# Graph attention layer followed by a top-two mixture-of-experts feed-forward block

A Trainium2 kernel in raw Bass, and a series of changes to it. Each change is traced through the code, then its result is given.

The kernel walks 4096 tokens in eight supertiles of 512, and for each supertile the Vector engine makes 32 masked attention chunks in a ring of four, which PE consumes and counts in `c_used`. The result of each supertile is then added to `x`, normalised by ACT into `xn2`, split into two F16 halves in `rows16`, transposed by PE and multiplied with the gate. Tokens of the first five supertiles are placed by expert into `sorted_x` by Pool's indirect DMAs and run as 27 tiles of 256 rows, while the last three supertiles run densely through all eight experts. Large buffers such as `gr`, `share3` and `x2` hold different tensors at different times. Each engine has its own instruction stream, and semaphores with counted waits order the accesses between engines, DMAs and instructions of one engine.

## The inputs

The reference program's inputs, by name, type and shape:

~~~text
x: float32 [4096, 128]
adj: int32 [4096, 4096]
L0_gnn_inlayer2: float32 [4096, 128]
L0_gnn_W: float32 [128, 128]
L0_gnn_b: float32 [128]
L0_gnn_w1: float32 [128]
L0_gnn_b1: float32 [1]
L0_gnn_w2: float32 [128]
L0_gnn_b2: float32 [1]
L0_ffn_gate_w: float32 [128, 8]
L0_ffn_gate_b: float32 [8]
L0_ffn_W1: float32 [8, 128, 256]
L0_ffn_b1: float32 [8, 256]
L0_ffn_W2: float32 [8, 256, 128]
L0_ffn_b2: float32 [8, 128]
~~~

## The kernel

This version passes the check below. Parts that the changes do not touch are left out, as marked.

~~~python
from contextlib import ExitStack
import concourse.bass as bass
from concourse import mybir
P = 128
ALU = mybir.AluOpType
ACT = mybir.ActivationFunctionType
F32 = mybir.dt.float32
F16 = mybir.dt.float16
U8 = mybir.dt.uint8
U32 = mybir.dt.uint32
I32 = mybir.dt.int32
AX_X = mybir.AxisListType.X
RMAX = bass.bass_isa.ReduceOp.max
SLOPE = 0.01
STEEP = 1.0 - SLOPE
LN_EPS = 1e-5
X_SCALE = 1024.0
W_SCALE = 256.0
C_SCALE = 64.0
ROUND = 2.0 ** 23
def gnn_moe_kernel(nc, x, adj, in2, gnn_w, gnn_b, gnn_w1, gnn_b1, gnn_w2, gnn_b2,
                   gate_w, gate_b, W1, b1, W2, b2, sorted_x, choice_y, out):
    N, D = x.shape
    E, _, H = W1.shape
    NK = N // P
    ST = 512
    NS = N // ST
    TS = ST // P
    Q = 4
    QJ = N // Q
    NB = QJ // P
    PR = 128
    NP = ST // PR
    PS_ = PR // 32
    SLOTS = 8
    STEPS = 8
    CR = 4
    FC = H // P
    LAG = 2
    RW = D + 4
    TW = 256
    TP = TW // P
    XR = 12
    YR = 12
    HR = 3
    HRD = 3
    GR = 3
    HEAD = 5
    GROUP = ((0, HEAD * TS), (HEAD * TS, HEAD * TS + TS), (HEAD * TS + TS, NK))
    NT = (2 * HEAD * ST + E * (TW - 1)) // TW
    STEPS_D = [(s, e) for s in range(HEAD, NS) for e in range(E)]
    ND = len(STEPS_D)
    ITEMS = [("dense", j) for j in range(E)] + [("tile", t) for t in range(NT)] + [("dense", j) for j in range(E, ND)]
    FIRST = E
    assert D == P and NS % 2 == 0 and FC == 2 and SLOTS == 2 * NP and TP == 2
    assert sorted_x.shape == (NT * TW, RW) and choice_y.shape == (2 * N + YR * TP * P, D)
    with ExitStack() as ctx:
        def sb(name, shape, dt=F32):
            return ctx.enter_context(nc.sbuf_tensor(name, shape, dt))
        def sem(name):
            return ctx.enter_context(nc.semaphore(name))
        bank = ctx.enter_context(nc.psum_tensor("bank", [P, 8, 512], F32))
# ... lines 63 to 65 left out
        Y = sb("Y", [P, NK, D])
# ... lines 67 to 145 left out
        def carve(words):
            at[0] += words
            return hid[:, at[0] - words:at[0]]
# ... lines 149 to 164 left out
        code = gr[:, 512:768].rearrange("p (n e) -> p n e", e=E)
        sel1 = gr[:, 768:1024].rearrange("p (n e) -> p n e", e=E)
        sel2 = gr[:, 1024:1280].rearrange("p (n e) -> p n e", e=E)
        sels = gr[:, 768:1280].rearrange("p (v n e) -> p v n e", v=2, e=E)
        rowv = gr[:, 1280:1280 + 6 * NK].rearrange("p (v n) -> p v n", v=6)
        sel16 = gr[:, 1472:1600].bitcast(F16).rearrange("p (n e) -> p n e", e=E)
        place = gr[:, 1600:1856].rearrange("p (n e) -> p n e", e=E)
        picked = gr[:, 1856:2368].rearrange("p (v n e) -> p v n e", v=2, e=E)
        slot = gr[:, 2368:2432].rearrange("p (v n) -> p v n", v=2)
        slot_i = gr[:, 2432:2496].bitcast(I32).rearrange("p (v n) -> p v n", v=2)
        share = rows[:, 0:HEAD * TS, D + 1:D + 3].rearrange("p n v -> p v n")
        tcount = gr[:, 2560:2568]
        tprod = gr[:, 2568:2632].rearrange("p (a b) -> p a b", a=E)
        tbase = gr[:, 2632:2640]
        tend = gr[:, 2640:2648]
        cw = gr[:, 2960:2960 + (NK - HEAD * TS) * E].rearrange("p (n e) -> p n e", e=E)
        tile_e = gr[0:1, 2900:2900 + NT]
        past = gr[0:1, 2648:2648 + NT * E].rearrange("p (t e) -> p t e", e=E)
        fill = share3[:, 0:YR * TP * RW].rearrange("p (n w) -> p n w", w=RW)
        xTd = [share3[:, w:w + ST].bitcast(F16).rearrange("p (v t) -> p v t", v=2) for w in (YR * TP * RW, 0, ST)]
        xT_of = lambda s: xT[:] if s < HEAD else xTd[s - HEAD]
        b2_raw = gr[0:1, 3072:3072 + E * D]
        b2_low = share3[0:1, YR * TP * RW:YR * TP * RW + E * D // 2].bitcast(F16)
        xin = in2_j
        in2T = x2[:, :, :].rearrange("p k d -> p (k d)")
        b_rep = c[:, 2, 2 * P:3 * P]
        small_in = sem("small_in")
        late_in = sem("late_in")
        in2_in = [sem(f"in2_in{i}") for i in range(2)]
        xj_in = [sem(f"xj_in{i}") for i in range(2)]
        xn_in = sem("xn_in")
        w_in = sem("w_in")
        adj_in = [sem(f"adj_in{i}") for i in range(2)]
        adj_part = [sem(f"adj_part{i}") for i in range(8)]
        pool_const = sem("pool_const")
# ... lines 200 to 206 left out
        b2_lo = sem("b2_lo")
        b2_split = sem("b2_split")
        ranks_const = sem("ranks_const")
        fill_made = sem("fill_made")
# ... lines 211 to 242 left out
        empty_ready = sem("empty_ready")
        mv2_ready = sem("mv2_ready")
        sd2_ready = sem("sd2_ready")
        rinv_ready = sem("rinv_ready")
        att_ready = sem("att_ready")
        xs_ready = sem("xs_ready")
        xn2_ready = sem("xn2_ready")
        xt_ready = sem("xt_ready")
        x2_kept = sem("x2_kept")
        nmr_ready = sem("nmr_ready")
        lgp_ready = sem("lgp_ready")
        lg_kept = sem("lg_kept")
        xld_ready = sem("xld_ready")
        xtok_ready = sem("xtok_ready")
        xtc_ready = sem("xtc_ready")
        lgd_ready = sem("lgd_ready")
        pr_ready = sem("pr_ready")
        sel_ready = sem("sel_ready")
        rank_ready = sem("rank_ready")
        slot_ready = sem("slot_ready")
        cw_ready = sem("cw_ready")
        expert_ready = sem("expert_ready")
        ids_moved = sem("ids_moved")
        sorted_in = [sem(f"sorted_in{v}") for v in range(2)]
        xt_in = [sem(f"xt_in{i}") for i in range(XR)]
# ... lines 268 to 285 left out
        out_done = sem("out_done")
        def need(eng, s, v):
            if not (isinstance(v, int) and v <= 0):
                eng.wait_ge(s, v)
        def by_chunk(t):
            return t.rearrange("(q b a e) d -> q a b e d", q=Q, b=NB, a=32, e=4)
# ... lines 292 to 296 left out
        ROWS = (1, 2, 5, 6, 7, 4)
        AHEAD = 8
        TURN = (0, 1, 2, 5)
        HB = (2, 4)
        TX = 5
        YB = (6, 1)
        HD = ((2, 3), (4, 0))
        CHOOSE = 12
        block = ctx.enter_context(nc.Block())
        @block.sync
        def _(sp):
            half = NK // 2
            sp.dma_start(W_sb[:], gnn_w).then_inc(small_in, 16)
            for v, src in enumerate((gnn_w1, gnn_w2)):
                sp.dma_start(w_col[:, v:v + 1], src.rearrange("(p a) -> p a", a=1)).then_inc(small_in, 16)
            for n in range(2):
                part = slice(n * half, (n + 1) * half)
                sp.dma_start(in2_j[:, part], by_k(in2)[:, part]).then_inc(in2_in[n], 16)
            sp.wait_ge(f1row_ready, NB)
            sp.dma_start(x2[:], x.rearrange("(n p) d -> p n d", p=P)).then_inc(xn_in, 16)
            sp.wait_ge(c_used, NK)
            sp.wait_ge(y_rows, NK + 1)
            sp.wait_ge(S_ready, 1)
            sp.wait_ge(adj_in[0], 64)
            sp.dma_start(w1raw, W1.rearrange("e d f -> d e f")).then_inc(w_in, 16)
            sp.dma_start(w2raw, W2.rearrange("e (c f) d -> f (e c) d", c=FC)).then_inc(w_in, 16)
            sp.dma_start(b2_raw, b2.rearrange("(a e) d -> a (e d)", a=1)).then_inc(b2_in, 16)
            sp.wait_ge(b2_lo, 1)
            sp.dma_start(b2hl[1:2], b2_low).then_inc(b2_split, 16)
            sp.wait_ge(fill_made, 1)
            sorted_p = sorted_x.rearrange("(n p) w -> p n w", p=P)
            for n0 in range(0, NT * TP, YR * TP):
                n1 = min(n0 + YR * TP, NT * TP)
                sp.dma_start(sorted_p[:, n0:n1], fill[:, 0:n1 - n0]).then_inc(filled, 16)
            def store_dense(s):
                sp.wait_ge(dadded, (s - HEAD + 1) * E)
                sp.dma_start(out_v[s], x2[:, s * TS:s * TS + TS, :]).then_inc(out_done, 16)
            for t in range(NT):
                if t == 0:
                    for s_in in sorted_in:
                        sp.wait_ge(s_in, 16 * HEAD * TS)
                    sp.wait_ge(turned, NS * NP)
                if t >= XR:
                    sp.wait_ge(y_out[(t - XR) % YR], 16 * TP * ((t - XR) // YR + 1))
                sp.dma_start(xt[:, t % XR].rearrange("p s w -> p (s w)"),
                             sorted_x[TW * t:TW * t + TW].rearrange("(p s) w -> p (s w)", s=TP)).then_inc(xt_in[t % XR], 16)
                if t == XR:
                    store_dense(HEAD)
            choice_v = choice_y[0:2 * N].rearrange("(v n t p) d -> n v p t d", v=2, t=TS, p=P)
            for t in range(NT - YR, NT):
                sp.wait_ge(y_out[t % YR], 16 * TP * (t // YR + 1))
            for s in range(HEAD):
                for v in range(2):
                    sp.dma_start(yin[:, s, v], choice_v[s, v]).then_inc(yin_in[s], 16)
            for s in range(HEAD):
                sp.wait_ge(out_added, s + 1)
                sp.dma_start(out_v[s], x2[:, s * TS:s * TS + TS, :]).then_inc(out_done, 16)
            for s in range(HEAD + 1, NS):
                store_dense(s)
            sp.wait_ge(out_done, 16 * NS)
        @block.gpsimd
        def _(pool):
# ... lines 359 to 376 left out
            pool.wait_ge(pool_step, 5)
            pool.tensor_scalar(upper[:], lower[:], -1.0, 1.0, ALU.mult, ALU.add).then_inc(pool_step, 1)
            def load_adj(s, par):
                need(pool, turned, (s - 1) * NP)
                for q in range(Q):
                    pool.dma_start(mask[32 * q:32 * q + 32, par * NP:par * NP + NP].rearrange("a p s j -> a (p s) j"),
                                   adj_v[s, q]).then_inc(adj_in[par], 16)
            for n in range(2):
                part = slice(n * NB // 2, (n + 1) * NB // 2)
                for q in range(Q):
                    pool.dma_start(dst_k(x_j, q)[:, part],
                                   by_chunk(x)[q].rearrange("a b e d -> a b (e d)")[:, part]).then_inc(xj_in[n], 16)
            for s in range(2):
                for p in range(NP):
# ... lines 391 to 396 left out
            def split(raw, hi, lo, done):
                n, splits[0] = splits[0], splits[0] + 1
                pool.tensor_scalar(raw, raw, W_SCALE, None, ALU.mult).then_inc(w_step, 1)
                pool.wait_ge(w_step, 2 * n + 1)
                pool.tensor_copy(hi, raw).then_inc(w_step, 1)
                pool.wait_ge(w_step, 2 * n + 2)
                pool.tensor_tensor(lo, raw, hi, ALU.subtract).then_inc(done, 1)
            pool.wait_ge(late_in, 16 * 5)
            split(gate_sb[:], gate_hl[:, 0:E], gate_hl[:, E:2 * E], gate_split)
# ... lines 406 to 409 left out
            pool.memset(scale16[:], C_SCALE)
            pool.memset(rows[:, :, D + 1:RW], 0.0)
            pool.wait_ge(pool_step, 8)
            pool.affine_select(out=before32[:], in_=before32[:], compare_op=ALU.is_ge, fill=0.0, base=-1,
                               pattern=[[1, P]], channel_multiplier=-1).then_inc(pool_step, 1)
            pool.affine_select(out=earlier[:], in_=earlier[:], compare_op=ALU.is_ge, fill=0.0, base=-1,
                               pattern=[[1, E], [-1, E]], channel_multiplier=0)
            pool.iota(row_id, [[P, NK]], base=0, channel_multiplier=1)
            pool.iota(tile_i[:], [[1, NT]], base=0, channel_multiplier=0).then_inc(pool_step, 1)
            pool.wait_ge(pool_step, 10)
            pool.tensor_copy(before16[:], before32[:])
            pool.tensor_copy(tile_no[:], tile_i[:]).then_inc(ranks_const, 1)
            load_adj(3, 1)
            def place_row(v, n):
                pool.indirect_dma_start(out=sorted_x, out_offset=bass.IndirectOffsetOnAxis(ap=slot_i[:, v, n:n + 1].bitcast(U32), axis=0),
                                        in_=rows[:, n], in_offset=None).then_inc(sorted_in[v], 16)
            def second_ids():
                n1 = GROUP[0][1]
                pool.wait_ge(sorted_in[0], 16 * n1)
                pool.tensor_scalar(row_id[:, 0:n1], row_id[:, 0:n1], float(N), None, ALU.add)
                pool.tensor_copy(share[:, 0], share[:, 1]).then_inc(ids_moved, 1)
                pool.wait_ge(ids_moved, 1)
            def place_choice(t):
                pool.wait_ge(y_done, t + 1)
                for i in range(TP):
                    pool.indirect_dma_start(out=choice_y, out_offset=bass.IndirectOffsetOnAxis(ap=xt_id[:, t % XR, i, D:D + 1].bitcast(U32), axis=0),
                                            in_=y_sb[:, t % YR, i], in_offset=None).then_inc(y_out[t % YR], 16)
            for s in range(4, NS):
                load_adj(s, s % 2)
                if s == 5:
                    pool.wait_ge(wsplit, 2)
                    pool.memset(fill, 0.0).then_inc(pool_step, 1)
                    pool.wait_ge(pool_step, 11)
                    pool.iota(fill[:, :, D].bitcast(I32), [[P, YR * TP]], base=2 * N, channel_multiplier=1).then_inc(fill_made, 1)
            pool.wait_ge(filled, 48)
            pool.wait_ge(slot_ready, 1)
            for n in range(HEAD * TS):
                place_row(0, n)
            second_ids()
            for n in range(HEAD * TS):
                place_row(1, n)
            pool.wait_ge(xs_ready, NS)
            pool.tensor_copy(x2[:, (NS - 1) * TS:NS * TS, :], xs[:]).then_inc(x2_kept, 1)
            for t in range(NT):
                place_choice(t)
            for s in range(HEAD):
                part = slice(s * TS, s * TS + TS)
                pool.wait_ge(yin_in[s], 32)
                pool.tensor_tensor(yin[:, s, 0], yin[:, s, 0], yin[:, s, 1], ALU.add).then_inc(first_added, 1)
                pool.wait_ge(first_added, s + 1)
                pool.tensor_tensor(x2[:, part], x2[:, part], yin[:, s, 0], ALU.add).then_inc(out_added, 1)
        @block.scalar
        def _(act):
            small = [                     (b_col[:], gnn_b.rearrange("(p a) -> p a", a=1)),
                     (gb12[:, 0:1], gnn_b1.rearrange("(p a) -> p a", a=1).partition_broadcast(P)),
                     (gb12[:, 1:2], gnn_b2.rearrange("(p a) -> p a", a=1).partition_broadcast(P)),
                     (gate_sb[:], gate_w), (gateb_sb[:], gate_b.rearrange("(a e) -> a e", a=1).partition_broadcast(P)),
                     (b1_sb[:], b1.rearrange("e (c f) -> (e c) f", c=FC)),
                     ]
            for n, (dst, src) in enumerate(small):
                if len(src.shape) == 3:
                    src = src.rearrange("p a e -> p (a e)")
                act.dma_start(dst, src).then_inc(small_in if n < 1 else late_in, 16)
            act.wait_ge(dve_const, 1)
            in2T_t = in2T.rearrange("d (b e q a1 a0) -> d a0 e q b a1", a0=8, e=4, q=Q, b=NB)
# ... lines 475 to 482 left out
            def normed(k0, k1):
                for k in range(k0, k1):
                    act.activation(xin[:, k], x_j[:, k], ACT.Identity, bias=nmrs[:, k:k + 1],
                                   scale=rs1[:, k:k + 1]).then_inc(xin_made, 1)
# ... lines 487 to 491 left out
            def g_part(b):
                act.wait_ge(f1row_ready, b + 1)
                act.activation(g_row[:, ST * b:ST * b + ST], bank[:, ROWS[b % len(ROWS)], :],
                               ACT.Exp, bias=bias_g[:], scale=STEEP).then_inc(grow_ready, 1)
            g_part(0)
            normed(NK // 2, NK)
            def post_a(s, par):
                act.wait_ge(c_used, s * NK + NK)
                act.activation(oT[:], bank[:, par, :], ACT.Copy).then_inc(oT_copied, 1)
            def post_b(s):
                act.wait_ge(xs_ready, s + 1)
                act.activation(x2[:, bass.ds(s * TS, TS), :], xs[:], ACT.Copy).then_inc(x2_kept, 1)
            def post_std(s):
                act.wait_ge(mv2_ready, s + 1)
                act.activation(sd2[:], mv2[:, :, 1], ACT.Sqrt, bias=eps2[:], scale=X_SCALE ** -2).then_inc(sd2_ready, 1)
            def post_c(s):
                if s < NS - 1:
                    act.wait_ge(x2_kept, s + 1)
                need(act, xld_ready, s)
                act.wait_ge(nmr_ready, s + 1)
                for t in range(TS):
                    ins = act.activation(xn2[:, t], xs[:, t], ACT.Identity, bias=nmr[:, t:t + 1], scale=rs2[:, t:t + 1])
                ins.then_inc(xn2_ready, 1)
                act.wait_ge(xn2_ready, s + 1)
                act.activation(rows16[:, s * TS:s * TS + TS, 0:D], xn2[:], ACT.Copy).then_inc(xtok_ready, 1)
            def post_d(s):
                act.wait_ge(xt_ready, s + 1)
                if s == HEAD:
                    act.wait_ge(b2_split, 16)
                if s == HEAD + 1:
                    act.wait_ge(filled, 48)
                act.activation(xT_of(s).rearrange("p v t -> p (v t)"), bank[:, 5, :].bitcast(F16), ACT.Copy).then_inc(xtc_ready, 1)
            def route_exp(r):
                n0, n1 = GROUP[r]
                act.wait_ge(lgd_ready, r + 1)
                act.activation(pr[:, n0:n1], lg[:, n0:n1], ACT.Exp).then_inc(pr_ready, 1)
            def supertile(s, first=False, last=False):
                par = s % 2
                for p in range(STEPS):
                    if first:
                        for k in range(AHEAD + 4 * p, min(AHEAD + 4 * p + 4, NK)):
                            act.activation(Y[:, k, 0:D - 1], x_j[:, k, 0:D - 1], ACT.Identity, bias=nmru[:, k:k + 1],
                                           scale=ru[:, k:k + 1]).then_inc(y_rows, 1)
                    if p == 0 and not first:
                        post_a(s - 1, 1 - par)
                    if p == 0 and s > HEAD:
                        route_exp(s - HEAD - 1)
                    if p == 2 and not first:
                        post_b(s - 1)
                    if p == 3 and not first:
# ... lines 542 to 560 left out
            def copy_x(t):
                act.wait_ge(turned_x, t + 1)
                need(act, h_ready, t - 1)
                act.activation(xtT[:, t % 2].rearrange("p v t -> p (v t)"), bank[:, TX, 0:TW].bitcast(F16),
                               ACT.Copy).then_inc(xtT_ready, 1)
            def gelu(t):
                act.wait_ge(h_ready, t + 1)
                need(act, hl_done, t - 1)
                for f in range(FC):
                    ins = act.activation(h[:, t % 2, f], bank[:, HB[(FIRST + t) % 2], TW * f:TW * f + TW], ACT.Gelu,
                                         bias=b1T[:, bass.ds(experts[t] * FC + f, 1)], scale=1.0 / (X_SCALE * W_SCALE))
                ins.then_inc(gelu_done, 1)
            def gelu_dense(j):
                e = STEPS_D[j][1]
                for f in range(FC):
                    act.wait_ge(dh_ready, FC * j + f + 1)
                    need(act, dlow_done, j + 1 - GR)
                    act.activation(hd[:, j % GR, f], bank[:, HD[ITEMS.index(("dense", j)) % 2][f], :], ACT.Gelu,
                                   bias=b1T[:, FC * e + f:FC * e + f + 1], scale=1.0 / (X_SCALE * W_SCALE)).then_inc(dgelu_done, 1)
            def high_dense(j):
                act.wait_ge(dgelu_done, FC * (j + 1))
                need(act, d2_done, j + 1 - HRD)
                act.activation(hdh[:, j % HRD], hd[:, j % GR], ACT.Copy, scale=C_SCALE).then_inc(dhigh_done, 1)
# ... lines 584 to 605 left out
        def _(dve):
            steps = [0, 0]
            def link(ins):
                steps[0] += 1
                ins.then_inc(dve_step, 1)
                dve.wait_ge(dve_step, steps[0])
# ... lines 612 to 626 left out
            def turn(n, p, par):
                if isinstance(n, int) and n == 0:
                    dve.wait_ge(adj_part[par * NP + p], 64)
                else:
                    dve.wait_ge(adj_in[par], 64 * n)
                dve.transpose(at32v[:, par, PS_ * p:PS_ * p + PS_, :].rearrange("p s w -> p (s w)"),
                              mask32[:, par * NP + p]).then_inc(turned, 1)
            def stats(k0, k1):
                for k in range(k0, k1):
                    ins = dve.bn_stats(st1[:, k], x_j[:, k])
                return ins
# ... lines 638 to 675 left out
            def row_chunk(k):
                dve.tensor_scalar(Y[:, k, 0:D - 1], x_j[:, k, 0:D - 1], mv1[:, k, 0:1], ru[:, k:k + 1],
                                  ALU.subtract, ALU.mult).then_inc(y_rows, 1)
            for k in range(AHEAD):
                row_chunk(k)
            turn(0, 3, 0)
            POST = 3
            def post_0(s):
                dve.wait_ge(oT_copied, s + 1)
                dve.tensor_scalar(empty[:], oT[:], 0.0, None, ALU.is_equal).then_inc(empty_ready, 1)
            def post_a(s):
                dve.wait_ge(n_ready, s + 1)
                dve.reciprocal(rinv[:].rearrange("p (b t) -> p b t", b=2), sums[:, :, :, D]).then_inc(rinv_ready, 1)
            def post_sum(s):
                dve.wait_ge(rinv_ready, s + 1)
                for t in range(TS):
                    own = x2[:, s * TS + t] if isinstance(s, int) else x2[:, bass.ds(s * TS + t, 1), :].squeeze(1)
                    ins = dve.scalar_tensor_tensor(xs[:, t], sums[:, t // 2, t % 2, 0:D], rinv[:, t:t + 1],
                                                   own, ALU.mult, ALU.add)
                ins.then_inc(xs_ready, 1)
            def post_b(s, n):
                if n == 0:
                    dve.wait_ge(xs_ready, s + 1)
                    for t in range(TS):
                        ins = dve.bn_stats(st2[:, t], xs[:, t])
                    ins.then_inc(post_step, 1)
                if n == 1:
                    for t in range(TS):
                        ins = dve.bn_aggr(mv2[:, t], st2[:, t])
                    ins.then_inc(mv2_ready, 1)
                if n == 2:
                    dve.wait_ge(sd2_ready, s + 1)
                    dve.reciprocal(rs2[:], sd2[:]).then_inc(post_step, 1)
                if n == 3:
                    dve.scalar_tensor_tensor(nmr[:], mv2[:, :, 0], -1.0, rs2[:], ALU.mult, ALU.mult).then_inc(nmr_ready, 1)
            def post_c(s):
                part = slice(s * TS, s * TS + TS)
                dve.wait_ge(xtok_ready, s + 1)
                dve.tensor_tensor(rows16[:, part, D:2 * D], xn2[:], rows16[:, part, 0:D], ALU.subtract).then_inc(xld_ready, 1)
            def post_d(s):
                halves = bank[:, 7, 0:2 * TS * E].rearrange("p (t v e) -> p t v e", v=2, e=E)
                dve.wait_ge(lgp_ready, s + 1)
                dve.scalar_tensor_tensor(lgl[:], halves[:, :, 1], 1.0 / (X_SCALE * W_SCALE),
                                         gateb_sb[:].unsqueeze(1).to_broadcast([P, TS, E]),
                                         ALU.mult, ALU.add).then_inc(post_step, 1)
                dve.wait_ge(post_step, s * POST + POST)
                dve.scalar_tensor_tensor(lg[:, s * TS:s * TS + TS, :], halves[:, :, 0], 1.0 / (X_SCALE * W_SCALE),
                                         lgl[:], ALU.mult, ALU.add).then_inc(lg_kept, 1)
            def route_a(r):
                n0, n1 = GROUP[r]
                dve.wait_ge(lg_kept, n1 // TS)
                L = lg[:, n0:n1, :]
                link(dve.tensor_reduce(rowv[:, 0, n0:n1], L, AX_X, ALU.max))
                tt(L, L, rowv[:, 0, n0:n1].unsqueeze(2).to_broadcast([P, n1 - n0, E]), ALU.subtract).then_inc(lgd_ready, 1)
            def route_b(r):
                n0, n1 = GROUP[r]
# ... lines 732 to 735 left out
                def mark(ins):
                    steps[0] += 1
                    ins.then_inc(dve_step, 1)
                    return steps[0]
# ... lines 740 to 764 left out
                if r > 0:
# ... lines 766 to 771 left out
                    dve.wait_ge(dve_step, done)
                    dve.scalar_tensor_tensor(cw[:, n0 - HEAD * TS:n1 - HEAD * TS], Pr, 1.0 / (C_SCALE * W_SCALE), tok(0), ALU.mult, ALU.mult).then_inc(cw_ready, 1)
                    return
                tt(sel16[:, n0:n1, :], s1, s2, ALU.add).then_inc(sel_ready, 1)
                done = mark(dve.reciprocal(row(0), row(1)))
                yield
# ... lines 778 to 806 left out
                dve.tensor_scalar(slot_i[:, :, n0:n1], slot[:, :, n0:n1], 0.0, None,
                                  ALU.add).then_inc(slot_ready, 1)
                dve.wait_ge(ranks_const, 1)
                done = mark(tt(past[:], tile_no[:].unsqueeze(2).to_broadcast([1, NT, E]),
# ... lines 811 to 816 left out
                dve.tensor_scalar(expert[:], tile_e, float(E - 1), None,
                                  ALU.min).then_inc(expert_ready, 1)
            BN = (12, 13, 17, 18)
            TURNS = (15, 20, 24, 28)
            routers = [route_b(r) for r in range(3)]
            def supertile(s, first=False, last=False):
                par = s % 2
                for k in range(NK):
                    if k == 0:
                        dve.wait_ge(turned, (s + 1) * NP)
                    if k == 0:
                        dve.wait_ge(grow_ready, 1 if first else NB)
                    need(dve, c_used, s * NK + k - CR + 1)
                    if not first and k in (BN[1], BN[3]):
                        dve.wait_ge(post_step, (s - 1) * POST + (1 if k == BN[1] else 2))
                    if s == HEAD + 1 and (4 <= k < 10 or k >= 13):
                        next(routers[0], None)
                    dve.scalar_tensor_tensor(
                        c[:, k % CR].rearrange("p (s i) -> p s i", i=32),
                        g_row[:, s * ST:s * ST + ST].rearrange("p (s i) -> p s i", i=32), r_col[:, k:k + 1],
                        at[:, par, :, k // 4, k % 4, :], ALU.max, ALU.min).then_inc(c_ready, 1)
                    if s == 1 and k == 2:
                        mean_rows()
                    if k in TURNS and not last:
                        turn((s + 1) // 2, TURNS.index(k), 1 - par)
                    if not first and k == 5:
                        post_0(s - 1)
                    if not first and k == 8:
                        post_a(s - 1)
                    if not first and k == 10:
                        dve.wait_ge(xn_in, 16)
                        need(dve, x2_kept, s - 1)
                        post_sum(s - 1)
                    if not first and k in BN:
                        post_b(s - 1, BN.index(k))
                    if not first and k == 23:
                        post_c(s - 1)
                    if not first and k == 30:
                        post_d(s - 1)
                    if s == 2 and 16 <= k < 24:
                        v, q = (k - 16) // 4, k % 4
                        if v == 0:
                            raw, hi, lo = (w.rearrange("p a b -> p (a b)")[:, 512 * q:512 * q + 512] for w in (w1raw, w1h[:], w1l[:]))
                        else:
                            raw, hi, lo = (w[:, 4 * q:4 * q + 4] for w in (w2raw, w2hl[:, :, 0, :], w2hl[:, :, 1, :]))
                        dve.wait_ge(whi_made, v + 1)
                        ins = dve.scalar_tensor_tensor(lo, raw, W_SCALE, hi, ALU.mult, ALU.subtract)
                        if k % 4 == 3:
                            ins.then_inc(wsplit, 1)
                    if s == 2 and k == 26:
                        dve.wait_ge(b2_hi, 1)
                        dve.wait_ge(wsplit, 2)
                        dve.scalar_tensor_tensor(b2_low, b2_raw, W_SCALE, b2hl[0:1], ALU.mult, ALU.subtract).then_inc(b2_lo, 1)
                    if s == HEAD + 1 and k == 0:
                        route_a(0)
                    if s == HEAD + 1 and (3 <= k < 10 or k >= 13):
                        next(routers[0], None)
                    if last and k == 0:
                        route_a(1)
                    if last and k >= 5:
                        next(routers[1], None)
            def mean_rows():
                dve.wait_ge(S_ready, 1)
                dve.wait_ge(pool_const, 1)
                link(dve.tensor_reduce(all_rows[:], bank[:, 3, :].rearrange("p (e d) -> p d e", d=D), AX_X, ALU.add))
                link(dve.tensor_scalar(all_rows[:], all_rows[:], ident[:, D - 1:D], None, ALU.mult))
                link(dve.tensor_copy(all_h[:, 0:D], all_rows[:]))
                dve.tensor_tensor(all_l[:, 0:D], all_rows[:], all_h[:, 0:D], ALU.subtract).then_inc(all_ready, 1)
            for s in range(NS):
                supertile(s, first=(s == 0), last=(s == NS - 1))
            def high(t):
                dve.wait_ge(gelu_done, t + 1)
                need(dve, ffn2_done, t + 1 - HR)
                dve.tensor_scalar(hh[:, t % HR], h[:, t % 2], C_SCALE, None, ALU.mult).then_inc(hh_done, 1)
            def low(t):
                dve.wait_ge(hh_done, t + 1)
                dve.scalar_tensor_tensor(hl[:, t % HR], h[:, t % 2], C_SCALE, hh[:, t % HR], ALU.mult,
                                         ALU.subtract).then_inc(hl_done, 1)
            def evict(t):
                dve.wait_ge(ffn2_done, t + 1)
                need(dve, y_out[t % YR], 16 * TP * (t // YR))
                for i in range(TP):
                    ins = dve.tensor_scalar(y_sb[:, t % YR, i], bank[:, YB[(FIRST + t) % 2], D * i:D * i + D],
                                            xt[:, t % XR, i, D + 1:D + 2], None, ALU.mult)
                ins.then_inc(y_done, 1)
            def low_dense(j):
                dve.wait_ge(dhigh_done, j + 1)
                dve.scalar_tensor_tensor(hdl[:, j % HRD], hd[:, j % GR], C_SCALE, hdh[:, j % HRD], ALU.mult,
                                         ALU.subtract).then_inc(dlow_done, 1)
            def add_dense(j):
                s, e = STEPS_D[j]
                dve.wait_ge(d2_done, j + 1)
                need(dve, dadded, j)
                if j % E == 0:
                    dve.wait_ge(cw_ready, 1 if j == 0 else 2)
                    dve.wait_ge(x2_kept, s + 1)
                for i in range(TS):
                    n = s * TS + i
                    ins = dve.scalar_tensor_tensor(x2[:, n], bank[:, YB[ITEMS.index(("dense", j)) % 2], D * i:D * i + D],
                                                   cw[:, n - HEAD * TS, e:e + 1], x2[:, n], ALU.mult, ALU.add)
                ins.then_inc(dadded, 1)
            def finish(item):
                if item[0] == "tile":
                    evict(item[1])
                else:
                    add_dense(item[1])
            post_0(NS - 1)
            for i, (kind, m) in enumerate(ITEMS):
                if i == 1:
                    post_a(NS - 1)
                    post_sum(NS - 1)
                    post_b(NS - 1, 0)
                if i > 0 and ITEMS[i - 1][0] == "dense":
                    low_dense(ITEMS[i - 1][1])
                if i == 1:
                    dve.wait_ge(post_step, (NS - 1) * POST + 1)
                    post_b(NS - 1, 1)
                if kind == "tile":
                    high(m)
                if i >= LAG:
                    finish(ITEMS[i - LAG])
                if kind == "tile":
                    low(m)
                if i == 3:
                    post_b(NS - 1, 2)
                    dve.wait_ge(post_step, (NS - 1) * POST + 2)
                    post_b(NS - 1, 3)
                if i == 4:
                    post_c(NS - 1)
                if i == 8:
                    post_d(NS - 1)
                if i == CHOOSE:
                    route_a(2)
                if i > CHOOSE:
                    next(routers[2], None)
            low_dense(ND - 1)
            for item in ITEMS[-LAG:]:
                finish(item)
        @block.tensor
        def _(pe):
            mm = pe.matmul
            pe.wait_ge(brep_done, 1)
            mm(bank[:, 4, 0:2], W_sb[:], w_col[:], start=True, stop=True)
            mm(bank[:, 4, 2:4], b_rep, w_col[:], start=True, stop=True).then_inc(gc_done, 1)
            pe.wait_ge(pool_const, 1)
            def turn_in2(b):
                pe.wait_ge(in2_in[b // (NB // 2)], 16)
                need(pe, in2t_act, b - 3)
                for e in range(4):
                    ins = pe.transpose(bank[:, TURN[b % 4], P * e:P * e + P], in2_j[:, 4 * b + e], ident[:])
                ins.then_inc(in2t_ready, 1)
            in2T_i = in2T.rearrange("d (b e q a) -> d q b a e", b=NB, e=4, q=Q)
            def f_cols(k):
                return mm(bank[:, 4, 32 + 2 * k:34 + 2 * k], in2T[:, P * k:P * k + P], G12[:, 0:2],
                          start=True, stop=True)
# ... lines 972 to 980 left out
            def f1_row(b):
                need(pe, grow_ready, b - len(ROWS) + 1)
                if b == ROWS.index(4):
                    pe.wait_ge(pmax_ready, 1)
                mm(bank[:, ROWS[b % len(ROWS)], :], G12[:, 0:1].to_broadcast([P, P]), in2T_i[:, b // 2, b % 2 * 4:b % 2 * 4 + 4],
                   start=True, stop=True).then_inc(f1row_ready, 1)
            for b in range(len(ROWS)):
                f1_row(b)
            def row_sum(n):
                pe.wait_ge(xin_made, 4 * n + 4)
                return mm(bank[:, 3, :], ones[:], xin[:, 4 * n:4 * n + 4].rearrange("p k d -> p (k d)"),
                          start=(n == 0), stop=(n == NK // 4 - 1))
            def post_a(s):
                pe.wait_ge(all_ready, 1)
                pe.wait_ge(oT_copied, s + 1)
                for t in range(TS):
                    mm(sums[:, t // 2, t % 2, 0:D + 1], oT[:, P * t:P * t + P], back[:, 0:D + 1], start=True, stop=False)
                    if t == 0:
                        pe.wait_ge(empty_ready, s + 1)
                    mm(sums[:, t // 2, t % 2, 0:D + 1], empty[:, P * t:P * t + P], all_h[:], start=False, stop=False)
                    ins = mm(sums[:, t // 2, t % 2, 0:D + 1], empty[:, P * t:P * t + P], all_l[:], start=False, stop=True)
                ins.then_inc(n_ready, 1)
            def post_b(s):
                pe.wait_ge(xld_ready, s + 1)
                dst = bank[:, 5, :].bitcast(F16)
                for v in range(2):
                    for t in range(TS):
                        col = v * ST + P * t
                        ins = pe.transpose(dst[:, col:col + P], rows16[:, s * TS + t, v * D:v * D + D], ident16[:])
                ins.then_inc(xt_ready, 1)
            def post_c(s):
                pe.wait_ge(gate_split, 1)
                pe.wait_ge(xtc_ready, s + 1)
                for t in range(TS):
                    dst = bank[:, 7, 2 * E * t:2 * E * t + 2 * E]
                    mm(dst, xT_of(s)[:, 0, P * t:P * t + P], gate_hl[:], start=True, stop=False)
                    ins = mm(dst[:, 0:E], xT_of(s)[:, 1, P * t:P * t + P], gate_hl[:, 0:E], start=False, stop=True)
                ins.then_inc(lgp_ready, 1)
            def rank():
                n0, g = 0, HEAD * TS
                pe.wait_ge(ranks_const, 1)
                pe.wait_ge(sel_ready, 1)
# ... lines 1023 to 1029 left out
                ins.then_inc(rank_ready, 1)
            def supertile(s, first=False, last=False):
                par = s % 2
                for k in range(NK):
# ... lines 1034 to 1054 left out
            for s in range(NS):
                supertile(s, first=(s == 0), last=(s == NS - 1))
            pe.wait_ge(wsplit, 2)
            pe.wait_ge(b2_split, 16)
            pe.wait_ge(b2_hi, 1)
            experts = []
            def turn_x(t):
                pe.wait_ge(xt_in[t % XR], 16 * (t // XR + 1))
                if t == 0:
                    pe.wait_ge(xtc_ready, NS)
                need(pe, xtT_ready, t)
                dst = bank[:, TX, 0:TW].bitcast(F16)
                for v in range(2):
                    for i in range(TP):
                        col = v * TW + P * i
                        ins = pe.transpose(dst[:, col:col + P], xt16[:, t % XR, i, v * D:v * D + D], ident16[:])
                ins.then_inc(turned_x, 1)
            w1h_, w1l_, w2_, b2_ = (w.rearrange("p a b -> p (a b)") for w in
                                    (w1h[:], w1l[:], w2hl[:].rearrange("p c v d -> p c (v d)"), b2hl[:].unsqueeze(1)))
            def gelu_of(item):
                if item[0] == "tile":
                    pe.wait_ge(gelu_done, item[1] + 1)
                else:
                    pe.wait_ge(dgelu_done, FC * (item[1] + 1))
            def added(item):
                if item[0] == "tile":
                    pe.wait_ge(y_done, item[1] + 1)
                else:
                    pe.wait_ge(dadded, item[1] + 1)
# ... lines 1084 to 1112 left out
            def ffn1_dense(i, j):
                s, e = STEPS_D[j]
                if i >= 2:
                    gelu_of(ITEMS[i - 2])
                for f in range(FC):
                    wh, wl = w1h[:, e, P * f:P * f + P], w1l[:, e, P * f:P * f + P]
                    dst, x = bank[:, HD[i % 2][f], :], xT_of(s)
                    mm(dst, wh, x[:, 0], start=True, stop=False)
                    mm(dst, wh, x[:, 1], start=False, stop=False)
                    mm(dst, wl, x[:, 0], start=False, stop=True).then_inc(dh_ready, 1)
# ... lines 1123 to 1140 left out
            def second(i):
                kind, m = ITEMS[i]
                if kind == "tile":
                    ffn2(i, m)
                else:
                    ffn2_dense(i, m)
# ... lines 1147 to 1167 left out
_INS = ["x", "adj", "L0_gnn_inlayer2", "L0_gnn_W", "L0_gnn_b", "L0_gnn_w1", "L0_gnn_b1", "L0_gnn_w2", "L0_gnn_b2",
        "L0_ffn_gate_w", "L0_ffn_gate_b", "L0_ffn_W1", "L0_ffn_b1", "L0_ffn_W2", "L0_ffn_b2"]
def kernel(**inputs):
# ... lines 1171 to 1175 left out
    for name in _INS:
        a = np.ascontiguousarray(inputs[name])
        arrays[f"in_{name}"] = a
        args.append(nc.dram_tensor(f"in_{name}", a.shape, mybir.dt.from_np(a.dtype), kind="ExternalInput").ap())
    n, d = inputs["x"].shape
    sorted_x = nc.dram_tensor("sorted_x", (27 * 256, d + 4), F32, kind="Internal").ap()
    choice_y = nc.dram_tensor("choice_y", (2 * n + 24 * P, d), F32, kind="Internal").ap()
    out = nc.dram_tensor("out", inputs["x"].shape, F32, kind="ExternalOutput").ap()
# ... lines 1184 to 1187 left out
~~~

## The check

Each version is built for the chip and then run in the instruction-level simulator with its race detector on. The run must end, and the outputs must be finite and agree with the reference within bounds. A version can fail by a data race (a PSUM bank conflict among them), a semaphore race, a deadlock, NaN or inf, wrong values, a read of memory that it has not written, or a refusal by the build. The simulator fills memory that was never written with NaN and refuses most reads of bytes that still belong to an earlier tile.

## Change 1, to the kernel above

~~~diff
--- before.py
+++ after.py
@@ -184,7 +184,7 @@
         xTd = [share3[:, w:w + ST].bitcast(F16).rearrange("p (v t) -> p v t", v=2) for w in (YR * TP * RW, 0, ST)]
         xT_of = lambda s: xT[:] if s < HEAD else xTd[s - HEAD]
         b2_raw = gr[0:1, 3072:3072 + E * D]
-        b2_low = share3[0:1, YR * TP * RW:YR * TP * RW + E * D // 2].bitcast(F16)
+        b2_low = gr[0:1, 2048:2048 + E * D // 2].bitcast(F16)
         xin = in2_j
         in2T = x2[:, :, :].rearrange("p k d -> p (k d)")
         b_rep = c[:, 2, 2 * P:3 * P]
@@ -252,6 +252,7 @@
         nmr_ready = sem("nmr_ready")
         lgp_ready = sem("lgp_ready")
         lg_kept = sem("lg_kept")
+        xlp_ready = sem("xlp_ready")
         xld_ready = sem("xld_ready")
         xtok_ready = sem("xtok_ready")
         xtc_ready = sem("xtc_ready")
@@ -420,6 +421,10 @@
             pool.tensor_copy(before16[:], before32[:])
             pool.tensor_copy(tile_no[:], tile_i[:]).then_inc(ranks_const, 1)
             load_adj(3, 1)
+            def low_rows(s):
+                pool.wait_ge(xtok_ready, s + 1)
+                pool.tensor_tensor(rows16[:, s * TS:s * TS + TS, D:2 * D], xn2[:], rows16[:, s * TS:s * TS + TS, 0:D],
+                                   ALU.subtract).then_inc(xlp_ready, 1)
             def place_row(v, n):
                 pool.indirect_dma_start(out=sorted_x, out_offset=bass.IndirectOffsetOnAxis(ap=slot_i[:, v, n:n + 1].bitcast(U32), axis=0),
                                         in_=rows[:, n], in_offset=None).then_inc(sorted_in[v], 16)
@@ -435,12 +440,15 @@
                     pool.indirect_dma_start(out=choice_y, out_offset=bass.IndirectOffsetOnAxis(ap=xt_id[:, t % XR, i, D:D + 1].bitcast(U32), axis=0),
                                             in_=y_sb[:, t % YR, i], in_offset=None).then_inc(y_out[t % YR], 16)
             for s in range(4, NS):
+                low_rows(s - 4)
                 load_adj(s, s % 2)
                 if s == 5:
                     pool.wait_ge(wsplit, 2)
                     pool.memset(fill, 0.0).then_inc(pool_step, 1)
                     pool.wait_ge(pool_step, 11)
                     pool.iota(fill[:, :, D].bitcast(I32), [[P, YR * TP]], base=2 * N, channel_multiplier=1).then_inc(fill_made, 1)
+            low_rows(4)
+            low_rows(5)
             pool.wait_ge(filled, 48)
             pool.wait_ge(slot_ready, 1)
             for n in range(HEAD * TS):
@@ -507,7 +515,8 @@
             def post_c(s):
                 if s < NS - 1:
                     act.wait_ge(x2_kept, s + 1)
-                need(act, xld_ready, s)
+                need(act, xlp_ready, min(s, HEAD + 1))
+                need(act, xld_ready, s - HEAD - 1)
                 act.wait_ge(nmr_ready, s + 1)
                 for t in range(TS):
                     ins = act.activation(xn2[:, t], xs[:, t], ACT.Identity, bias=nmr[:, t:t + 1], scale=rs2[:, t:t + 1])
@@ -516,8 +525,6 @@
                 act.activation(rows16[:, s * TS:s * TS + TS, 0:D], xn2[:], ACT.Copy).then_inc(xtok_ready, 1)
             def post_d(s):
                 act.wait_ge(xt_ready, s + 1)
-                if s == HEAD:
-                    act.wait_ge(b2_split, 16)
                 if s == HEAD + 1:
                     act.wait_ge(filled, 48)
                 act.activation(xT_of(s).rearrange("p v t -> p (v t)"), bank[:, 5, :].bitcast(F16), ACT.Copy).then_inc(xtc_ready, 1)
@@ -849,7 +856,7 @@
                         post_sum(s - 1)
                     if not first and k in BN:
                         post_b(s - 1, BN.index(k))
-                    if not first and k == 23:
+                    if last and k == 23:
                         post_c(s - 1)
                     if not first and k == 30:
                         post_d(s - 1)
@@ -863,9 +870,8 @@
                         ins = dve.scalar_tensor_tensor(lo, raw, W_SCALE, hi, ALU.mult, ALU.subtract)
                         if k % 4 == 3:
                             ins.then_inc(wsplit, 1)
-                    if s == 2 and k == 26:
+                    if s == 2 and k == 24:
                         dve.wait_ge(b2_hi, 1)
-                        dve.wait_ge(wsplit, 2)
                         dve.scalar_tensor_tensor(b2_low, b2_raw, W_SCALE, b2hl[0:1], ALU.mult, ALU.subtract).then_inc(b2_lo, 1)
                     if s == HEAD + 1 and k == 0:
                         route_a(0)
@@ -1001,7 +1007,10 @@
                     ins = mm(sums[:, t // 2, t % 2, 0:D + 1], empty[:, P * t:P * t + P], all_l[:], start=False, stop=True)
                 ins.then_inc(n_ready, 1)
             def post_b(s):
-                pe.wait_ge(xld_ready, s + 1)
+                if s < HEAD + 1:
+                    pe.wait_ge(xlp_ready, s + 1)
+                else:
+                    pe.wait_ge(xld_ready, s - HEAD)
                 dst = bank[:, 5, :].bitcast(F16)
                 for v in range(2):
                     for t in range(TS):
~~~

The change gives the subtraction that fills the low half of `rows16` to Pool's `low_rows` for six supertiles, moves `b2_low` from `share3` to `gr`, and drops the waits tied to its old place. Two things are to be checked: whether the DMA into `b2hl[1:2]` has read `b2_low` before `route_b` writes `picked` and `slot`, and whether `xlp_ready` and `xld_ready` order every `xn2` reuse.

`b2_low` now takes words 2048 to 2559 of `gr` on partition 0, since 1024 F16 values fill 512 words. `picked` is words 1856 to 2367, and its second half starts at word 2112. SP reads `b2_low` in `sp.dma_start(b2hl[1:2], b2_low).then_inc(b2_split, 16)`. The Trainium skill's page on DMA says that only the full completion count shows a transfer to be done.

With ACT's wait removed, `pe.wait_ge(b2_split, 16)` is what remains, behind PE's loop over eight supertiles. `route_b(0)` advances in the Vector engine's supertile 6, before that engine has made the chunks of supertile 7 that PE's loop consumes, so PE's wait cannot stand before it. Its write of `picked`, in the lines left out, and its printed write of `slot_i`, words 2432 to 2495, meet bytes that the DMA may still be reading: a data race.

`xlp_ready` reaches 6 from `low_rows` and `xld_ready` reaches 2 from `post_c(6)` and `post_c(7)`. For supertile 7 ACT asks for 6 and 1, which covers every earlier reader of `xn2`.

Verdict: it fails with a data race.

Result: the version failed with a data race.

~~~text
RaceCondition: Single-core race (core 0)
WRITE(share1) without proper synchronization with prior op READ(share1) that updates b2_split to 16, but this WRITE only waited on b2_split >= 0. The prior op is SDMA packets on HWDGE queue of SP (qSPDynamicHW) engines 0,1,2,3,4,5,6,7,8,9,10,11,12,13,14,15 (#8 on engine 0).
Prior Instruction I-67 :  SP DMACopy wait:S[b2_lo]>=1 out=[dt.float16@b2hl_set+1024:[[1024, 1], [64, 16], [1, 64]]] in=[dt.float16@share1_set+4096:[[8192, 1], [64, 16], [1, 64]]] queue=qSPDynamicHW mode=Copy oob_is_err=True cce_op=AluOpType.bypass single_packet=False ant_dge_precooked=False  update:S[b2_split]+=16
[cut]
~~~

## Change 2, to the kernel above

This one passes the check and is taken as given; a later change starts from it.

~~~diff
--- before.py
+++ after.py
@@ -920,6 +920,12 @@
                     evict(item[1])
                 else:
                     add_dense(item[1])
+            def add_choices(s):
+                part = slice(s * TS, s * TS + TS)
+                dve.wait_ge(yin_in[s], 32)
+                dve.tensor_tensor(x2[:, part], x2[:, part], yin[:, s, 0], ALU.add).then_inc(first_added, 1)
+                dve.wait_ge(first_added, s + 1)
+                dve.tensor_tensor(x2[:, part], x2[:, part], yin[:, s, 1], ALU.add).then_inc(out_added, 1)
             post_0(NS - 1)
             for i, (kind, m) in enumerate(ITEMS):
                 if i == 1:
~~~

## Change 3, to the kernel above

~~~diff
--- before.py
+++ after.py
@@ -252,6 +252,7 @@
         nmr_ready = sem("nmr_ready")
         lgp_ready = sem("lgp_ready")
         lg_kept = sem("lg_kept")
+        xlp_ready = sem("xlp_ready")
         xld_ready = sem("xld_ready")
         xtok_ready = sem("xtok_ready")
         xtc_ready = sem("xtc_ready")
@@ -420,6 +421,10 @@
             pool.tensor_copy(before16[:], before32[:])
             pool.tensor_copy(tile_no[:], tile_i[:]).then_inc(ranks_const, 1)
             load_adj(3, 1)
+            def low_rows(s):
+                pool.wait_ge(xtok_ready, s + 1)
+                pool.tensor_tensor(rows16[:, s * TS:s * TS + TS, D:2 * D], xn2[:], rows16[:, s * TS:s * TS + TS, 0:D],
+                                   ALU.subtract).then_inc(xlp_ready, 1)
             def place_row(v, n):
                 pool.indirect_dma_start(out=sorted_x, out_offset=bass.IndirectOffsetOnAxis(ap=slot_i[:, v, n:n + 1].bitcast(U32), axis=0),
                                         in_=rows[:, n], in_offset=None).then_inc(sorted_in[v], 16)
@@ -435,12 +440,15 @@
                     pool.indirect_dma_start(out=choice_y, out_offset=bass.IndirectOffsetOnAxis(ap=xt_id[:, t % XR, i, D:D + 1].bitcast(U32), axis=0),
                                             in_=y_sb[:, t % YR, i], in_offset=None).then_inc(y_out[t % YR], 16)
             for s in range(4, NS):
+                low_rows(s - 4)
                 load_adj(s, s % 2)
                 if s == 5:
                     pool.wait_ge(wsplit, 2)
                     pool.memset(fill, 0.0).then_inc(pool_step, 1)
                     pool.wait_ge(pool_step, 11)
                     pool.iota(fill[:, :, D].bitcast(I32), [[P, YR * TP]], base=2 * N, channel_multiplier=1).then_inc(fill_made, 1)
+            low_rows(4)
+            low_rows(5)
             pool.wait_ge(filled, 48)
             pool.wait_ge(slot_ready, 1)
             for n in range(HEAD * TS):
@@ -507,7 +515,8 @@
             def post_c(s):
                 if s < NS - 1:
                     act.wait_ge(x2_kept, s + 1)
-                need(act, xld_ready, s)
+                need(act, xlp_ready, min(s, HEAD + 1))
+                need(act, xld_ready, s - HEAD - 1)
                 act.wait_ge(nmr_ready, s + 1)
                 for t in range(TS):
                     ins = act.activation(xn2[:, t], xs[:, t], ACT.Identity, bias=nmr[:, t:t + 1], scale=rs2[:, t:t + 1])
@@ -849,7 +858,7 @@
                         post_sum(s - 1)
                     if not first and k in BN:
                         post_b(s - 1, BN.index(k))
-                    if not first and k == 23:
+                    if last and k == 23:
                         post_c(s - 1)
                     if not first and k == 30:
                         post_d(s - 1)
@@ -1001,7 +1010,10 @@
                     ins = mm(sums[:, t // 2, t % 2, 0:D + 1], empty[:, P * t:P * t + P], all_l[:], start=False, stop=True)
                 ins.then_inc(n_ready, 1)
             def post_b(s):
-                pe.wait_ge(xld_ready, s + 1)
+                if s < HEAD + 1:
+                    pe.wait_ge(xlp_ready, s + 1)
+                else:
+                    pe.wait_ge(xld_ready, s - HEAD)
                 dst = bank[:, 5, :].bitcast(F16)
                 for v in range(2):
                     for t in range(TS):
~~~

The change moves the low-half subtraction into `rows16` for the first six supertiles from the Vector engine to Pool's `low_rows`, signalled by `xlp_ready`. Two things are to be checked: whether Pool's `xtok_ready` waits, placed before `load_adj`, can always be met without the adjacency loads queued behind them, and whether `xlp_ready` and `xld_ready` together cover each supertile once in `post_b` and `post_c`.

`low_rows(s)` waits for `xtok_ready` of s + 1, raised by ACT's `post_c(s)`. That needs `nmr_ready`, made by the Vector engine at k 18 of supertile s + 1, whose turns read adjacency through supertile s + 2. On Pool `low_rows(s)` stands behind `load_adj(s + 3, ...)` for s of 0 to 3 and behind supertile 7's load for 4 and 5, so those loads are already issued. The `turned` wait in `load_adj(s + 3, ...)`, 4(s + 2), is met by turns of the Vector engine's supertile s. PE's old wait needed the Vector engine at k 23; the new one needs k 18. No circle closes.

Pool increments `xlp_ready` six times, and `post_b` asks for 1 to 6. `post_c(6)` and `post_c(7)` raise `xld_ready` to 2, and `post_b` asks for 1 and 2. ACT rewrites `xn2` after `min(s, HEAD + 1)` and, for 7, one `xld_ready`, so all earlier readers are done. `place_row` follows `slot_ready`, which follows `lg_kept` of 5 and through PE's `post_b(4)` the fifth `xlp_ready`.

Verdict: it passes the check.

Result: the version passed the check.

## Change 4, on top of change 2

~~~diff
--- before.py
+++ after.py
@@ -452,12 +452,6 @@
             pool.tensor_copy(x2[:, (NS - 1) * TS:NS * TS, :], xs[:]).then_inc(x2_kept, 1)
             for t in range(NT):
                 place_choice(t)
-            for s in range(HEAD):
-                part = slice(s * TS, s * TS + TS)
-                pool.wait_ge(yin_in[s], 32)
-                pool.tensor_tensor(yin[:, s, 0], yin[:, s, 0], yin[:, s, 1], ALU.add).then_inc(first_added, 1)
-                pool.wait_ge(first_added, s + 1)
-                pool.tensor_tensor(x2[:, part], x2[:, part], yin[:, s, 0], ALU.add).then_inc(out_added, 1)
         @block.scalar
         def _(act):
             small = [                     (b_col[:], gnn_b.rearrange("(p a) -> p a", a=1)),
@@ -955,6 +949,8 @@
                     route_a(2)
                 if i > CHOOSE:
                     next(routers[2], None)
+                if i >= len(ITEMS) - HEAD:
+                    add_choices(i - len(ITEMS) + HEAD)
             low_dense(ND - 1)
             for item in ITEMS[-LAG:]:
                 finish(item)
~~~

The change removes Pool's closing additions of `yin` to `x2` and calls `add_choices` on the Vector engine during the last `HEAD` items. Two things are to be checked: whether each `yin_in` wait can be met without Vector-engine work that comes after it, and whether both additions into `x2` are ordered after the `x2_kept` writes and each other, before the store that waits on `out_added`.

`ITEMS` has 8 + 27 + 16 = 51 entries, so `add_choices(0)` to `add_choices(4)` run at i of 46 to 50. SP loads `yin` once all 27 tiles have met their `y_out` waits; Pool's `place_choice(t)` raises those after `y_done` of t + 1. The last tile is item 34, and `finish` evicts it at i 36, ten steps before the first `yin_in` wait. SP's earlier `store_dense(HEAD)` needs `dadded` of 8, reached at i 9. Two DMAs of 16 give each `yin_in[s]` its 32, with no Vector work after the wait needed.

At supertile 7, k 10, the Vector engine waits for `x2_kept` of 6. Pool's own increment needs `xs_ready` of 8, which is made later, so these six are ACT's copies for supertiles 0 to 5. The parts 0 to 4 are therefore written, and `add_dense` touches only chunks from 20 up. The second addition waits for `first_added` of s + 1 and then raises `out_added`, five times in all; SP stores part s after `out_added` of s + 1. Both sums are in `x2` before each store.

Verdict: it passes the check.

Result: the version passed the check.
